# A change to a kernel

A Trainium2 kernel in raw Bass. Each change is traced through the code before it is run; then its result is given, and at the end why.

## The inputs

From the reference program:

~~~python
kernel_name = 'mk_macaron_d2_jaxref_r8_0972d0'
~~~

The reference program's inputs, by name, type and shape:

~~~text
L0_attn_u: float32 [1, 2048, 512]
L0_attn_Lambda_ri: float32 [64, 2]
L0_attn_p_ri: float32 [64, 2]
L0_attn_q_ri: float32 [64, 2]
L0_attn_Vc_ri: float32 [64, 64, 2]
L0_attn_Ct_ri: float32 [1, 64, 2]
L0_attn_Bp: float32 [64, 1]
L0_attn_D: float32 [1]
L0_attn_log_step: float32 [1]
L0_ffn_qweight: int32 [512, 384]
L0_ffn_weight_scale: float32 [512, 1]
L0_ffn_weight_zero_point: float32 [512, 1]
L0_ffn_bias: float32 [512]
L1_attn_Lambda_ri: float32 [64, 2]
L1_attn_p_ri: float32 [64, 2]
L1_attn_q_ri: float32 [64, 2]
L1_attn_Vc_ri: float32 [64, 64, 2]
L1_attn_Ct_ri: float32 [1, 64, 2]
L1_attn_Bp: float32 [64, 1]
L1_attn_D: float32 [1]
L1_attn_log_step: float32 [1]
L1_ffn_W_gate: float32 [1376, 512]
L1_ffn_W_up: float32 [1376, 512]
L1_ffn_W_down: float32 [512, 1376]
~~~

## The kernel

This version passes the check below. Parts that the changes do not touch are left out, as marked.

~~~python
from contextlib import ExitStack
from dataclasses import dataclass
import numpy as np
import concourse.bass as bass
from concourse import mybir
F32 = mybir.dt.float32
F32R = mybir.dt.float32r
I32 = mybir.dt.int32
ALU = mybir.AluOpType
ACT = mybir.ActivationFunctionType
AX = mybir.AxisListType
P = 128
ROWS = 2048
D = 512
# ... lines 15 to 18 left out
KT = D // P
FT = (F + P - 1) // P
CONST_COLUMNS = 5
BLK = 4
STATS_AHEAD, RSTD_AHEAD, NORM_AHEAD, XT_AHEAD = 7, 6, 5, 4
LN_SLOTS = 8
XT_SLOTS = 4
EMB_SLOTS = 2
UNITS = 4
UTILES = 8
STEPS = UNITS * FT
# ... lines 30 to 37 stand in the diff
READS = 7
HALF = KT // 2
(LAM_R, LAM_I, P_R, P_I, Q_R, Q_I, CT_R, CT_I, LOGSTEP, D_0, D_1) = range(11)
# ... lines 41 to 56 left out
def plan_items():
    items, last, counts = [], {}, {"light": 0, "prep": 0}
# ... lines 59 to 61 left out
        last[tile] = ("light", n + 1)
        counts["light"] = n + 1
    def prep(tile):
        items.append(Item("prep", 0, tile, counts["prep"], last[tile]))
        counts["prep"] += 1
    def ffn(u):
        for half in range(2):
            for r in range(BLK):
                last[unit_tile(u, half, r)] = ("ffn", UTILES * u + BLK * half + r + 1)
    for t in range(TILES):
# ... lines 72 to 78 stand in the diff
            prep(p)
    before_units = len(items)
    starts = {0: before_units}
    for t in range(UTILES, TILES):
# ... lines 83 to 85 left out
    for t in range(UTILES):
# ... lines 87 to 91 left out
    for t in range(UTILES, TILES):
        light("conv", 1, t)
    for t in range(UTILES, TILES):
        prep(t)
    starts[3] = len(items)
    return items, before_units, starts
# ... lines 98 to 111 stand in the diff
    if u == 0:
        return [n for n in range(PRE) if ITEMS[n].kind == "prep" and ITEMS[n].number // 2 == pair]
    n = UNIT_ITEMS[u - 1] + EMBEDDED[u - 1] + 2 * s
# ... lines 115 to 117 left out
def tp_bank(n):
    if n < PRE:
# ... lines 120 to 126 left out
def build(nc, x_in, params, qweight, qshift, qrows, qbias, wgu, wdown, cos_in, sin_in, omega_in, table_in, out):
    with ExitStack() as ctx:
        cursor = [(nc.sbuf_base + 255) // 256 * 256]
        def overlay(name, shape, dt, at):
            return nc.alloc_sbuf_tensor_at(name, shape, dt, offset=at)
        def nbytes(shape):
            return (int(np.prod(shape[1:])) * 4 + 31) // 32 * 32
        def sb(name, shape, dt):
            at = cursor[0]
            cursor[0] += nbytes(shape)
            return overlay(name, shape, dt, at), at
        def sem(name):
            return ctx.enter_context(nc.semaphore(name))
# ... lines 140 to 149 stand in the diff
        XEl, _ = sb("xt_embedded_lo", [P, KT, EMB_SLOTS, P], F32R)
        H1, h1_at = sb("second_hidden", [P, FT, D], F32)
        TOE1h, _ = sb("toeplitz_1_hi", [P, D], F32R)
        TOE1l, _ = sb("toeplitz_1_lo", [P, D], F32R)
        SNAP, snap_at = sb("snapshots", [P, 3, D], F32)
        GU, _ = sb("gate_up", [P, 3, D], F32)
        TMP1, tmp1_at = sb("pair_work", [P, 3, D], F32)
        LN, _ = sb("normalised", [P, LN_SLOTS, D], F32)
        ident, _ = sb("identity", [P, P], F32)
        bnst, _ = sb("bn_stats", [P, LN_SLOTS, 6], F32)
        mv, _ = sb("mean_var", [P, LN_SLOTS, 2], F32)
        veps, _ = sb("var_eps", [P, LN_SLOTS, 1], F32)
        rstd, _ = sb("rstd", [P, LN_SLOTS, 1], F32)
        nmr, _ = sb("minus_mean_rstd", [P, LN_SLOTS, 1], F32)
        minus_mean, _ = sb("minus_mean", [P, LN_SLOTS, 1], F32)
# ... lines 165 to 172 stand in the diff
        XG = [overlay(f"pair_second_{i}", [P, 2, P], F32, at + 1024) for i, at in enumerate((snap_at, tmp1_at))]
        TS = [overlay(f"pair_sums_{i}", [P, 4, 2, P], F32, at + 2048) for i, at in enumerate((snap_at, tmp1_at))]
        XTh = overlay("xt_hi", [P, KT, XT_SLOTS, P], F32R, r_at)
        XTl = overlay("xt_lo", [P, KT, XT_SLOTS, P], F32R, r_at + 4 * KT * XT_SLOTS * P)
        Qh = overlay("dequant_hi", [P, KT, D], F32R, h1_at)
        Ql = overlay("dequant_lo", [P, KT, D], F32R, h1_at + 4 * KT * D)
        biasB = overlay("half_bias", [P, D], F32, h1_at + 8 * KT * D)
        TOE0h = overlay("toeplitz_0_hi", [P, D], F32R, h1_at + 8 * KT * D + 4 * D)
# ... lines 181 to 183 left out
        sc = [op_at]
        def scratch(name, shape, dt=F32):
# ... lines 186 to 205 left out
        part = scratch("numer_parts", [P, 4, 2])
# ... lines 207 to 215 left out
        fold = scratch("folded_roots", [P, 6, HALF, 2])
        tw = scratch("twist_tmp", [P, 2, P])
# ... lines 218 to 224 stand in the diff
            return front[(7 * k + product) % 2]
        params_in = sem("params_in")
# ... lines 227 to 268 left out
        bias_added = sem("bias_added")
        acc_ready = sem("acc_ready")
# ... lines 271 to 283 stand in the diff
        snap_done = sem("snapshot_done")
        front_read = sem("front_read")
# ... lines 286 to 313 left out
        def wait_pass(eng, q):
            if q % FT == FT - 1:
                eng.wait_ge(down_ready, (q // FT + 1) * BLK)
            else:
                eng.wait_ge(pass_done, q // FT * (FT - 1) + q % FT + 1)
# ... lines 319 to 339 left out
        def rstd_step(pool, n):
            slot = n % LN_SLOTS
            pool.wait_ge(stats_ready, n + 1)
            nc.gpsimd.tensor_tensor(minus_mean[:, slot, :], mv[:, slot, 0:1], consts[:, 2:3], ALU.mult
                                    ).then_inc(mean_negated, 1)
            nc.gpsimd.tensor_tensor(veps[:, slot, :], mv[:, slot, 1:2], consts[:, 0:1], ALU.add).then_inc(eps_added, 1)
            pool.wait_ge(eps_added, n + 1)
            nc.gpsimd.tensor_tensor(rstd[:, slot, :], veps[:, slot, :], consts[:, 1:2], ALU.pow).then_inc(rstd_made, 1)
            pool.wait_ge(rstd_made, n + 1)
            pool.wait_ge(mean_negated, n + 1)
            nc.gpsimd.tensor_tensor(nmr[:, slot, :], minus_mean[:, slot, :], rstd[:, slot, :], ALU.mult
                                    ).then_inc(rstd_ready, 1)
        def norm_step(act, n):
            slot = n % LN_SLOTS
            if n >= LN_SLOTS:
                act.wait_ge(transposed, n - LN_SLOTS + 1)
            act.wait_ge(rstd_ready, n + 1)
            nc.scalar.activation(LN[:, slot, :], x_tile(ITEMS[n].tile), ACT.Identity, bias=nmr[:, slot, :],
                                 scale=rstd[:, slot, :]).then_inc(norm_done, 1)
        def transpose_step(pe, n):
            pe.wait_ge(norm_done, n + 1)
            o = front[tp_bank(n)]
            for j in range(KT):
                last = nc.tensor.transpose(o[:, j * P:(j + 1) * P], LN[:, n % LN_SLOTS, j * P:(j + 1) * P], ident[:])
            last.then_inc(transposed, 1)
        def bank(n):
            return front[tp_bank(n)][:, :].rearrange("p (j r) -> p j r", j=KT)
        def xt_hi_step(act, n):
            hi, _, slots = xt_buffers(n)
# ... lines 369 to 372 left out
            nc.scalar.activation(hi, bank(n), ACT.Copy).then_inc(xt_hi_done, 1)
        def xt_lo_step(dve, n):
            hi, lo, _ = xt_buffers(n)
            dve.wait_ge(xt_hi_done, ITEMS[n].number + 1)
            nc.vector.tensor_tensor(lo, bank(n), hi.bitcast(F32), ALU.subtract).then_inc(xt_ready, 1)
        def update_step(dve, n):
            dve.wait_ge(acc_ready, ITEMS[n].number + 1)
            xt = x_tile(ITEMS[n].tile)
            nc.vector.tensor_tensor(xt, sum_bank(n)[:], xt, ALU.add).then_inc(light_updated, 1)
        def operand(t, first, last, s):
            return t[:, first:last, :, s * P:(s + 1) * P]
        def pair_copies(act, pair):
            s, w = pair % BLK, pair % 2
            a, b = pair_items(pair)
            act.wait_ge(transposed, b + 1)
            if pair >= 2:
                act.wait_ge(pair_step, 4 * (pair - 1))
            if pair >= BLK and s == 0:
                act.wait_ge(front_read, READS * FT * (pair // BLK))
            nc.scalar.activation(XF[w][:], bank(a)[:, 0:2, :], ACT.Copy).then_inc(pair_copied, 1)
            nc.scalar.activation(XG[w][:], bank(b)[:, 0:2, :], ACT.Copy).then_inc(pair_copied, 1)
            nc.scalar.activation(operand(OPh, B11, B21 + 1, s), bank(a).rearrange("p (h j) r -> p h j r", h=2), ACT.Copy
                                 ).then_inc(pair_hi, 1)
            nc.scalar.activation(operand(OPh, B22, B22 + 1, s), bank(b)[:, 2:4, :].unsqueeze(1), ACT.Copy
                                 ).then_inc(pair_hi, 1)
        def pair_sums(dve, pair):
            w = pair % 2
            a, b = pair_items(pair)
            t1, t2, t3, t4 = (TS[w][:, i, :, :] for i in range(4))
            base = 4 * pair
            dve.wait_ge(pair_copied, 2 * pair + 2)
            dve.wait_ge(pair_hi, 2 * pair + 2)
            if pair >= 2:
                dve.wait_ge(sums_lo, pair - 1)
            nc.vector.tensor_tensor(t1, bank(b)[:, 0:2, :], XF[w][:], ALU.subtract).then_inc(pair_step, 1)
            nc.vector.tensor_tensor(t3, bank(b)[:, 2:4, :], XG[w][:], ALU.subtract).then_inc(pair_step, 1)
            dve.wait_ge(pair_step, base + 1)
            nc.vector.tensor_tensor(t2, bank(b)[:, 2:4, :], t1, ALU.subtract).then_inc(pair_step, 1)
            dve.wait_ge(pair_step, base + 3)
            nc.vector.tensor_tensor(t4, bank(a)[:, 2:4, :], t2, ALU.subtract).then_inc(pair_step, 1)
        def pair_lows(dve, pair):
            s = pair % BLK
            a, b = pair_items(pair)
            nc.vector.tensor_tensor(operand(OPl, B11, B21 + 1, s), bank(a).rearrange("p (h j) r -> p h j r", h=2),
                                    operand(OPh, B11, B21 + 1, s).bitcast(F32), ALU.subtract).then_inc(pair_lo, 1)
            nc.vector.tensor_tensor(operand(OPl, B22, B22 + 1, s), bank(b)[:, 2:4, :].unsqueeze(1),
                                    operand(OPh, B22, B22 + 1, s).bitcast(F32), ALU.subtract).then_inc(pair_lo, 1)
        def sums_hi_step(act, pair):
            act.wait_ge(pair_step, 4 * pair + 4)
            nc.scalar.activation(operand(OPh, T1, T4N + 1, pair % BLK), TS[pair % 2][:], ACT.Copy).then_inc(sums_hi, 1)
        def sums_lo_step(pool, pair):
            pool.wait_ge(sums_hi, pair + 1)
            nc.gpsimd.tensor_tensor(operand(OPl, T1, T4N + 1, pair % BLK), TS[pair % 2][:],
                                    operand(OPh, T1, T4N + 1, pair % BLK).bitcast(F32), ALU.subtract
                                    ).then_inc(sums_lo, 1)
        def wait_pair_banks(eng, pair):
# ... lines 429 to 470 stand in the diff
            def load_first_x(h):
                two = slice(2 * h, 2 * h + 2)
                sp.dma_start(X[:, two, :], x_v[:, two, :]).then_inc(x_first_in[h], 16)
            def load_quantised(j):
                sp.dma_start(qraw[:, j, :], qweight[:, j, :]).then_inc(quant_in[j], 16)
            load_first_x(0)
            sp.dma_start(qsh[:], qshift).then_inc(rows_in, 16)
            sp.dma_start(zsB[:], qrows.partition_broadcast(P)).then_inc(rows_in, 16)
            load_quantised(0)
            sp.dma_start(ident[:], table_in[:, IDENT:IDENT + P]).then_inc(ident_in, 16)
# ... lines 481 to 483 left out
            sp.dma_start(X[:, BLK:2 * BLK, :], x_v[:, BLK:2 * BLK, :]).then_inc(x_in_sem[1], 16)
            sp.dma_start(biasB[:], qbias.partition_broadcast(P)).then_inc(bias_in, 16)
            sp.dma_start(om[:], omega_in.partition_broadcast(P)).then_inc(omega_in_sem, 16)
            sp.dma_start(tab[:], table_in).then_inc(tables_in, 16)
            sp.dma_start(X[:, 2 * BLK:3 * BLK, :], x_v[:, 2 * BLK:3 * BLK, :]).then_inc(x_in_sem[2], 16)
# ... lines 489 to 520 stand in the diff
                    load_down(PASSES * u + FT + j + WD_RING)
                    if u >= 2 and j == 3:
                        store(u, 0, 0, BLK)
            for r in range(BLK):
                store(3, 1, r, r + 1)
            sp.wait_ge(stored, 16 * (3 + BLK))
        @block.gpsimd
        def _(pool):
            TT = nc.gpsimd.tensor_tensor
            values = (EPS, -0.5, -1.0, float(np.e), 2.0)
            for i, value in enumerate(values):
# ... lines 532 to 555 left out
            for j in range(KT):
                pool.wait_ge(dequant_hi, j + 1)
                TT(Ql[:, j, :], wq[:, j, :], Qh[:, j, :].bitcast(F32), ALU.subtract).then_inc(dequant_split, 1)
# ... lines 559 to 592 left out
            for n in range(PRE):
                if ITEMS[n].kind == "quant":
                    bias_step(n)
                if n + RSTD_AHEAD < PRE:
                    rstd_step(pool, n + RSTD_AHEAD)
                if n == NUMERATORS_AT:
                    numerators()
                if n == 2:
                    pool.wait_ge(den_squared, 2)
                    TT(mag[:], mag[:], tmp[:], ALU.add).then_inc(mag_ready, 1)
                if n in range(4, 4 + KT):
# ... lines 604 to 611 stand in the diff
                pool.wait_ge(silu_done, 2 * k + 2)
                pool.wait_ge(front_read, READS * k + C22)
                if u:
                    pool.wait_ge(hid_ready, PASSES * (u - 1) + FT + f + 1)
                TT(H1[:, f, :], g1, u1, ALU.mult).then_inc(h1_made, 1)
            for u in range(UNITS):
                for f in range(FT):
# ... lines 619 to 636 stand in the diff
                act.wait_ge(coef_ready, 1)
                act.wait_ge(omega_in_sem, 16)
                nc.scalar.activation(den_r[:], om[:, 0, :], ACT.Copy, scale=small[:, 1:2]).then_inc(den_scaled, 1)
                nc.scalar.activation(den_i[:], om[:, 2, :], ACT.Copy, scale=small[:, 8:9]).then_inc(den_scaled, 1)
# ... lines 641 to 644 left out
            def toe_round(layer):
                act.wait_ge(toe_ready, layer + 1)
                nc.scalar.activation(TOEh[layer][:], toe[:, layer, :], ACT.Copy).then_inc(toe_hi, 1)
            def dequant_round(j):
                act.wait_ge(dequant_ready, j + 1)
                nc.scalar.activation(Qh[:, j, :], wq[:, j, :], ACT.Copy).then_inc(dequant_hi, 1)
# ... lines 651 to 653 left out
            nc.scalar.activation(zsB[:, 1, :], zsB[:, 1, :], ACT.Copy, scale=0.5).then_inc(scale_halved, 1)
# ... lines 655 to 663 left out
            nc.scalar.activation(biasB[:], biasB[:], ACT.Copy, scale=0.5).then_inc(bias_ready, 1)
            den_scale()
            for n in range(PRE):
# ... lines 667 to 669 left out
                elif m < PRE and second_of_pair(m):
                    pair_copies(act, ITEMS[m].number // 2)
                if n + NORM_AHEAD < PRE:
                    norm_step(act, n + NORM_AHEAD)
                if n + 3 < PRE and second_of_pair(n + 3):
                    sums_hi_step(act, ITEMS[n + 3].number // 2)
                if n == 1:
                    den_square()
# ... lines 678 to 685 stand in the diff
                nc.scalar.activation(m1, sum_of(k, M1)[:], ACT.Copy).then_inc(snap_done, 1)
            def silu(k, t, read):
                act.wait_ge(front_read, READS * k + read)
                nc.scalar.activation(t, t, ACT.Silu).then_inc(silu_done, 1)
            def hidden_hi(q, src):
                if q >= 2:
                    wait_pass(act, q - 2)
                nc.scalar.activation(Hh[:, q % 2, :], src, ACT.Copy).then_inc(hid_hi, 1)
            def second_hidden_hi(u, j):
                act.wait_ge(h1_made, FT * u + j + 1)
                hidden_hi(PASSES * u + FT + j, H1[:, j, :])
            for u in range(UNITS):
                for f in range(FT):
                    k, q = FT * u + f, PASSES * u + f
                    if f:
# ... lines 701 to 728 stand in the diff
        def _(dve):
            chain = [0]
# ... lines 731 to 734 left out
            V = nc.vector
# ... lines 736 to 744 left out
            V.tensor_reduce(vec[:, :, 0:1], bprod[:], AX.X, ALU.add).then_inc(b_ready, 1)
# ... lines 746 to 771 left out
            def denominators_re():
# ... lines 773 to 775 left out
                V.scalar_tensor_tensor(out=den_r[:], in0=om[:, 2, :], scalar=col(LAM_I), in1=den_r[:],
                                       op0=ALU.mult, op1=ALU.add).then_inc(den_ready, 1)
            def denominators_im():
                V.scalar_tensor_tensor(out=den_i[:], in0=om[:, 1, :], scalar=nli, in1=den_i[:],
                                       op0=ALU.mult, op1=ALU.add).then_inc(den_ready, 1)
# ... lines 781 to 825 left out
            def twist(layer):
                for c in range(HALF):
# ... lines 828 to 833 left out
                    last = V.scalar_tensor_tensor(out=A2[:, layer, c, :], in0=sn, scalar=e, in1=tw[:, 1, :],
# ... lines 835 to 837 left out
                last.then_inc(twisted_ready, 1)
            def strip(layer):
# ... lines 840 to 842 left out
                V.scalar_tensor_tensor(out=toe[:, layer, 0:P], in0=tab[:, IDENT:IDENT + P], scalar=col(D_0 + layer),
                                       in1=toe[:, layer, 0:P], op0=ALU.mult, op1=ALU.add).then_inc(toe_ready, 1)
            def strip_lo(layer):
                dve.wait_ge(toe_hi, layer + 1)
                V.tensor_tensor(TOEl[layer][:], toe[:, layer, :], TOEh[layer][:].bitcast(F32),
                                ALU.subtract).then_inc(toe_split, 1)
            for n in range(PRE):
# ... lines 850 to 877 left out
                    twist(1)
                if n in (14, 15):
# ... lines 880 to 889 stand in the diff
                V.tensor_tensor(out, sum_of(k, product)[:], other, ALU.add).then_inc(front_read, 1)
            def first_gate(k):
                dve.wait_ge(snap_done, k + 1)
# ... lines 893 to 900 stand in the diff
                add(k, M5, T_SUM, g1, u2)
                add(k, M7, U3, u3, u2)
                dve.wait_ge(front_read, READS * k + T_SUM)
                add(k, M7, C22, u1, g1)
            def first_hidden(k):
                dve.wait_ge(front_read, READS * k + U3)
                add(k, M4, C21, u3, u3)
# ... lines 908 to 912 left out
            def hidden_lo(q, src):
                dve.wait_ge(hid_hi, q + 1)
                V.tensor_tensor(Hl[:, q % 2, :], src, Hh[:, q % 2, :].bitcast(F32), ALU.subtract).then_inc(hid_ready, 1)
            def ffn_update(u, half, r):
                dve.wait_ge(down_ready, UTILES * u + BLK * half + r + 1)
                xt = x_tile(unit_tile(u, half, r))
                V.scalar_tensor_tensor(out=xt, in0=acc[r][:], scalar=0.5, in1=xt, op0=ALU.mult, op1=ALU.add
                                       ).then_inc(ffn_updated, 1)
            for u in range(UNITS):
# ... lines 922 to 937 stand in the diff
                        xt_lo_step(dve, embedded_item(u, f - 1))
                    first_hidden(k)
                    second_gate(k)
# ... lines 941 to 957 stand in the diff
        def _(pe):
            T = nc.tensor
# ... lines 960 to 962 left out
            def products(n):
                it = ITEMS[n]
                xth, xtl, _ = xt_buffers(n)
                o_all = sum_bank(n)
                for j in range(KT):
                    if it.kind == "quant":
                        wh, wl, lo = Qh[:, j, :], Ql[:, j, :], 0
                        if it.number < TILES:
                            pe.wait_ge(dequant_split, j + 1)
                    else:
                        wh, wl, lo = TOEh[it.layer][:, 0:D - j * P], TOEl[it.layer][:, 0:D - j * P], j * P
# ... lines 974 to 976 left out
                    last = T.matmul(o, xtl[:, j, :], wh, start=False, stop=(j == KT - 1))
                last.then_inc(acc_ready, 1)
            def cauchy():
                pe.wait_ge(inv_den_ready, 2 * KT)
                pe.wait_ge(numer_ready, 8)
                for c in range(KT):
                    o = acc[2][:, c * 16:(c + 1) * 16]
                    T.matmul(o, Rr[:, c * P:(c + 1) * P], rhs1[:].rearrange("p l e -> p (l e)"), start=True, stop=False)
                    last = T.matmul(o, Ri[:, c * P:(c + 1) * P], rhs2[:].rearrange("p l e -> p (l e)"),
                                    start=False, stop=True)
                last.then_inc(cauchy_ready, 1)
            def toeplitz(layer):
                pe.wait_ge(twisted_ready, layer + 1)
                pe.wait_ge(waves_in, 32)
                for c in range(HALF):
                    T.matmul(acc[2 + layer][:], A1[:, layer, c, :], cosT[:, c, :], start=(c == 0), stop=False)
                    last = T.matmul(acc[2 + layer][:], A2[:, layer, c, :], sinT[:, c, :], start=False,
                                    stop=(c == HALF - 1))
                last.then_inc(toeplitz_sum, 1)
            for n in range(PRE):
# ... lines 997 to 1010 left out
                if n + XT_AHEAD < PRE:
# ... lines 1012 to 1015 left out
                    toeplitz(0)
                    toeplitz(1)
# ... lines 1018 to 1025 stand in the diff
                    elif f == 0 and u:
                        pe.wait_ge(ffn_updated, UTILES * (u - 1) + BLK + r + 1)
                    elif f == 0:
                        pe.wait_ge(light_updated, LIGHTS_BEFORE_UNITS)
                    hh, hl = Hh[:, q % 2, r * P:(r + 1) * P], Hl[:, q % 2, r * P:(r + 1) * P]
                    T.matmul(acc[r][:], hh, wh, start=(f == 0), stop=False)
                    T.matmul(acc[r][:], hh, wl, start=False, stop=False)
                    last = T.matmul(acc[r][:], hl, wh, start=False, stop=(f == FT - 1))
                    if f == FT - 1:
                        last.then_inc(down_ready, 1)
                if f < FT - 1 and rs[-1] == BLK - 1:
                    last.then_inc(pass_done, 1)
# ... lines 1038 to 1063 left out
                for n in pair_items(pair):
                    transpose_step(pe, n)
            ALL = list(range(BLK))
# ... lines 1067 to 1073 stand in the diff
                    last = T.matmul(o, wl, xh, start=False, stop=(j == 1))
                last.then_inc(m_ready, 1)
            for u in range(UNITS):
                for f in range(FT):
# ... lines 1078 to 1084 stand in the diff
                    if k:
                        pe.wait_ge(front_read, READS * (k - 1) + C12)
# ... lines 1087 to 1093 stand in the diff
                    product(k, M5, S1, T1)
                    pe.wait_ge(front_read, READS * k + U2)
                    product(k, M7, S3, T3)
                    if 2 <= f < 2 + EMBEDDED[u]:
# ... lines 1098 to 1100 left out
                    elif f == FT - 1:
                        down(q - 1, ALL[:2])
                    elif f:
# ... lines 1104 to 1109 stand in the diff
                    product(k, M3, S4, B22)
                    if f == FT - 1:
                        down(q - 1, ALL[2:])
                for j in range(-1, FT - 1):
                    if u + 1 < UNITS and j in PAIR_BEFORE_PASS:
                        pair_transposes(BLK * (u + 1) + PAIR_BEFORE_PASS[j])
                    down(PASSES * u + FT + j, ALL)
            down(UNITS * PASSES - 1, ALL)
def constants():
# ... lines 1119 to 1136 left out
    flat = lambda a: rows(a).reshape(P, -1)
# ... lines 1138 to 1143 left out
def layout(inp):
    a = {n: np.asarray(v) for n, v in inp.items()}
    rows = []
    for layer in ("L0", "L1"):
        g = lambda n: a[f"{layer}_attn_{n}"]
        col = lambda v: np.broadcast_to(v.reshape(-1, 1), (NS, 1))
        rows.append(np.concatenate([
            g("Lambda_ri"), g("p_ri"), g("q_ri"), g("Ct_ri").reshape(NS, 2), col(g("log_step")),
            col(a["L0_attn_D"]), col(a["L1_attn_D"]), col(np.zeros(1, np.float32)),
            g("Vc_ri").transpose(0, 2, 1).reshape(NS, 2 * NS),
            np.broadcast_to(g("Bp").reshape(1, NS), (NS, NS))], axis=1))
    k = np.arange(D)
    q = a["L0_ffn_qweight"].T[3 * (k // 4) + np.array([0, 0, 1, 2])[k % 4]]
    pad = FT * P - F
    def blocks(w):
        return np.pad(w.T, ((0, 0), (0, pad))).reshape(KT, P, FT, P).transpose(1, 2, 0, 3)
    gate, up = blocks(a["L1_ffn_W_gate"]), blocks(a["L1_ffn_W_up"])
    wgu = np.concatenate([up[:, :, 0:2], gate[:, :, 0:2], gate[:, :, 2:4], up[:, :, 2:4]], axis=2)
    down = np.pad(a["L1_ffn_W_down"].T, ((0, pad), (0, 0))).reshape(FT, P, D).transpose(1, 0, 2)
    c = np.ascontiguousarray
    return {
        "x_in": c(a["L0_attn_u"]), "params": c(np.concatenate(rows, axis=0)),
        "qweight": c(q.reshape(KT, P, D).transpose(1, 0, 2)),
        "qrows": c(np.stack([a["L0_ffn_weight_zero_point"].reshape(D), a["L0_ffn_weight_scale"].reshape(D)])),
        "qbias": c(a["L0_ffn_bias"]), "wgu": c(wgu.reshape(P, FT, -1)), "wdown": c(down),
    } | constants()
_INS = ["x_in", "params", "qweight", "qshift", "qrows", "qbias", "wgu", "wdown", "cos_in", "sin_in", "omega_in",
        "table_in"]
def kernel(**inputs):
# ... lines 1173 to 1176 left out
    args = [nc.dram_tensor(n, arrays[n].shape, mybir.dt.from_np(arrays[n].dtype), kind="ExternalInput").ap()
            for n in _INS]
    args.append(nc.dram_tensor("out", (1, ROWS, D), F32, kind="ExternalOutput").ap())
# ... lines 1180 to 1182 left out
~~~

## The check

Each version is built for the chip and then run in the instruction-level simulator with its race detector on. The run must end, and the outputs must be finite and agree with the reference within bounds. A version can fail by a data race, a semaphore race, a deadlock, NaN or inf, wrong values, a read of memory that it has not written, or a refusal by the build. The simulator fills memory that was never written with NaN and refuses most reads of bytes that still belong to an earlier tile.

## Change 1, to the kernel above

~~~diff
--- before.py
+++ after.py
@@ -30,8 +30,10 @@
 PASSES = 2 * FT
 WD_RING = 3
 HALF_D = D // 2
-A11, A12, A22, S1, S2, S3, S4 = range(7)
-A21_RAW = 0
+S4, A22, A11, A12, S2, S1, S3 = range(7)
+A21_RAW = S4
+RAW_BLOCKS = 4
+FIRST_OPERANDS, LAST_OPERANDS = (A11, S3 + 1), (S4, A22 + 1)
 B11, B21, B22, T1, T2, T3, T4N = range(7)
 M1, M2, M6, M5, M7, M4, M3 = range(1, 8)
 C11, U2, T_SUM, U3, C22, C21, C12 = range(1, 8)
@@ -72,7 +74,7 @@
         light("quant", 0, t)
     for t in range(TILES):
         light("conv", 0, t)
-    after = {8: (0, 1), 10: (2, 3), 11: (4, 5), 12: (6, 7)}
+    after = {UTILES - 1 + p: (p,) for p in range(UTILES)}
     for t in range(TILES):
         light("quant", 0, t)
         for p in after.get(t, ()):
@@ -98,14 +100,13 @@
 ITEMS, PRE, UNIT_ITEMS = plan_items()
 LIGHTS_BEFORE_UNITS = 3 * TILES
 EMBEDDED = {0: 0, 1: UTILES, 2: UTILES, 3: 0}
-LN_OF_STEP = {u: {f: [] for f in range(FT)} for u in range(UNITS)}
+STATS_OF_STEP = {u: {f: [] for f in range(FT)} for u in range(UNITS)}
 for _u in range(UNITS - 1):
     for _e in range(EMBEDDED[_u]):
-        LN_OF_STEP[_u][_e].append(UNIT_ITEMS[_u] + _e)
-    for _s in range(BLK):
-        _f = 7 + _s if EMBEDDED[_u] else 3 + _s
-        for _i in range(2):
-            LN_OF_STEP[_u][_f].append(UNIT_ITEMS[_u] + EMBEDDED[_u] + 2 * _s + _i)
+        STATS_OF_STEP[_u][_e].append(UNIT_ITEMS[_u] + _e)
+    for _p in range(UTILES):
+        _f = 7 + _p // 2 if EMBEDDED[_u] else 1 + _p
+        STATS_OF_STEP[_u][_f].append(UNIT_ITEMS[_u] + EMBEDDED[_u] + _p)
 PAIR_BEFORE_PASS = {-1: 0, 1: 1, 3: 2, 5: 3}
 def pair_items(pair):
     u, s = pair // BLK, pair % BLK
@@ -140,10 +141,8 @@
         X, _ = sb("x_rows", [P, TILES, D], F32)
         OPh, op_at = sb("row_operands_hi", [P, 7, 2, D], F32R)
         OPl, _ = sb("row_operands_lo", [P, 7, 2, D], F32R)
-        Wh, _ = sb("weight_operands_hi", [P, 2, 7, 2, P], F32R)
-        Wl, wl_at = sb("raw_and_weight_operands_lo", [P, 2, 8, 2, P], F32R)
-        WDh, _ = sb("down_hi", [P, WD_RING, D], F32R)
-        WDl, wdl_at = sb("down_lo", [P, WD_RING, D], F32R)
+        W, w_at = sb("weight_operands", [P, 2, 2, 7, 2 * P], F32R)
+        WD, wd_at = sb("down_weights", [P, WD_RING, 2, D], F32R)
         Hh, r_at = sb("hidden_hi", [P, 2, D], F32R)
         Hl, _ = sb("hidden_lo", [P, 2, D], F32R)
         XEh, _ = sb("xt_embedded_hi", [P, KT, EMB_SLOTS, P], F32R)
@@ -165,8 +164,10 @@
         consts, _ = sb("constant_columns", [P, CONST_COLUMNS], F32)
         silu_warm, _ = sb("silu_of_a_constant", [P, 1], F32)
         assert cursor[0] <= nc.sbuf_usable_end, (cursor[0], nc.sbuf_usable_end)
-        Wr = overlay("raw_weights", [P, 2, 8, 2, P], F32, wl_at)
-        WDr = overlay("raw_down", [P, WD_RING, D], F32, wdl_at)
+        Wr = overlay("raw_weights", [P, 2, 2, 7, 2 * P], F32, w_at)
+        WDr = overlay("raw_down", [P, WD_RING, 2, D], F32, wd_at)
+        saved_w = nc.dram_tensor("saved_weights", (FT, P, 2, 7, 2 * P), F32R).ap()
+        saved_wd = nc.dram_tensor("saved_down", (FT, P, 2, D), F32R).ap()
         m1, u2, u3 = SNAP[:, 0, :], SNAP[:, 1, :], SNAP[:, 2, :]
         g0, u1, g1 = GU[:, 0, :], GU[:, 1, :], GU[:, 2, :]
         XF = [overlay(f"pair_first_{i}", [P, 2, P], F32, at) for i, at in enumerate((snap_at, tmp1_at))]
@@ -218,7 +219,7 @@
         A1 = scratch("twisted_1", [P, 2, HALF, P])
         A2 = scratch("twisted_2", [P, 2, HALF, P])
         toe = scratch("toeplitz_f32", [P, 2, D])
-        assert sc[0] <= wl_at
+        assert sc[0] <= w_at + 4 * 7 * 2 * P
         front = [ctx.enter_context(nc.psum_tensor(f"front{i}", [P, D], F32)) for i in range(4)]
         acc = [ctx.enter_context(nc.psum_tensor(f"acc{i}", [P, D], F32)) for i in range(BLK)]
         def sum_of(k, product):
@@ -271,13 +272,15 @@
         stored = sem("stored")
         light_updated = sem("light_updated")
         ffn_updated = sem("ffn_updated")
-        w_in = [sem("w_in_even"), sem("w_in_odd")]
+        w_in = [sem("w_raw_in_even"), sem("w_raw_in_odd")]
+        w_first_in = [sem("w_first_in_even"), sem("w_first_in_odd")]
+        w_last_in = [sem("w_last_in_even"), sem("w_last_in_odd")]
+        w_saved = [sem("w_saved_even"), sem("w_saved_odd")]
+        wd_saved = [sem(f"wd_saved_{i}") for i in range(WD_RING)]
         wd_in = [sem(f"wd_in_{i}") for i in range(WD_RING)]
         w_step = sem("weight_sums")
-        w_raw_hi = sem("weight_raw_hi")
-        w_sum_hi = sem("weight_sum_hi")
-        w_raw_ready = sem("weight_raw_ready")
-        w_sum_ready = sem("weight_sum_ready")
+        w_hi = sem("weight_hi")
+        w_ready = sem("weight_ready")
         wd_hi = sem("down_weight_hi")
         wd_ready = sem("down_weight_ready")
         m_ready = sem("product_ready")
@@ -429,42 +432,47 @@
             eng.wait_ge(pair_lo, 2 * pair + 2)
         def second_of_pair(n):
             return n < PRE and ITEMS[n].kind == "prep" and ITEMS[n].number % 2 == 1
-        def flat(t, k, first, last):
-            return t[:, k % 2, first:last, :, :].rearrange("p o j c -> p (o j c)")
-        def weight_raw_hi(act, k):
-            act.wait_ge(w_in[k % 2], 16 * (k // 2 + 1))
-            nc.scalar.activation(flat(Wh, k, A11, A22 + 1), flat(Wr, k, 1, 4), ACT.Copy
-                                 ).then_inc(w_raw_hi, 1)
-        def weight_sums(dve, k):
-            raw = lambda i: flat(Wr, k, i, i + 1)
+        HI, LO = 0, 1
+        def flat(t, k, part, first, last):
+            return t[:, k % 2, part, first:last, :].rearrange("p o c -> p (o c)")
+        def weight_hi(act, k, first, last):
+            if first == A22:
+                act.wait_ge(w_in[k % 2], 16 * (k // 2 + 1))
+            else:
+                act.wait_ge(w_step, 4 * k + 4)
+            nc.scalar.activation(flat(W, k, HI, first, last), flat(Wr, k, LO, first, last), ACT.Copy).then_inc(w_hi, 1)
+        def weight_hi_raw(act, k):
+            weight_hi(act, k, A22, A12 + 1)
+        def weight_hi_sums(act, k):
+            weight_hi(act, k, S2, S3 + 1)
+            weight_hi(act, k, S4, S4 + 1)
+        def raw_block(k, i):
+            return flat(Wr, k, LO, i, i + 1)
+        def weight_sums_a(dve, k):
             dve.wait_ge(w_in[k % 2], 16 * (k // 2 + 1))
-            nc.vector.tensor_tensor(raw(1 + S1), raw(A21_RAW), raw(1 + A22), ALU.add).then_inc(w_step, 1)
-            nc.vector.tensor_tensor(raw(1 + S3), raw(1 + A11), raw(A21_RAW), ALU.subtract).then_inc(w_step, 1)
-            dve.wait_ge(w_step, 4 * k + 1)
-            nc.vector.tensor_tensor(raw(1 + S2), raw(1 + S1), raw(1 + A11), ALU.subtract).then_inc(w_step, 1)
+            nc.vector.tensor_tensor(raw_block(k, S1), raw_block(k, A21_RAW), raw_block(k, A22), ALU.add).then_inc(w_step, 1)
+            nc.vector.tensor_tensor(raw_block(k, S3), raw_block(k, A11), raw_block(k, A21_RAW), ALU.subtract
+                                    ).then_inc(w_step, 1)
+        def weight_sums_b(dve, k):
+            dve.wait_ge(w_step, 4 * k + 2)
+            nc.vector.tensor_tensor(raw_block(k, S2), raw_block(k, S1), raw_block(k, A11), ALU.subtract
+                                    ).then_inc(w_step, 1)
             dve.wait_ge(w_step, 4 * k + 3)
-            nc.vector.tensor_tensor(raw(1 + S4), raw(1 + A12), raw(1 + S2), ALU.subtract).then_inc(w_step, 1)
-        def weight_sum_hi(act, k):
-            act.wait_ge(w_step, 4 * k + 4)
-            nc.scalar.activation(flat(Wh, k, S1, S4 + 1), flat(Wr, k, 1 + S1, 2 + S4), ACT.Copy
-                                 ).then_inc(w_sum_hi, 1)
-        def weight_raw_lo(dve, k):
-            dve.wait_ge(w_raw_hi, k + 1)
+            nc.vector.tensor_tensor(raw_block(k, S4), raw_block(k, A12), raw_block(k, S2), ALU.subtract
+                                    ).then_inc(w_step, 1)
+        def weight_lows(dve, k):
             dve.wait_ge(w_step, 4 * k + 4)
-            nc.vector.tensor_tensor(flat(Wl, k, 1, 4), flat(Wr, k, 1, 4),
-                                    flat(Wh, k, A11, A22 + 1).bitcast(F32), ALU.subtract).then_inc(w_raw_ready, 1)
-        def weight_sum_lo(pool, k):
-            pool.wait_ge(w_sum_hi, k + 1)
-            nc.gpsimd.tensor_tensor(flat(Wl, k, 1 + S1, 2 + S4), flat(Wr, k, 1 + S1, 2 + S4),
-                                    flat(Wh, k, S1, S4 + 1).bitcast(F32), ALU.subtract).then_inc(w_sum_ready, 1)
+            for i, (first, last) in enumerate(((A22, A12 + 1), (S2, S3 + 1), (S4, S4 + 1))):
+                dve.wait_ge(w_hi, 3 * k + i + 1)
+                nc.vector.tensor_tensor(flat(W, k, LO, first, last), flat(Wr, k, LO, first, last),
+                                        flat(W, k, HI, first, last).bitcast(F32), ALU.subtract).then_inc(w_ready, 1)
         def down_weight_hi(act, q):
             act.wait_ge(wd_in[q % WD_RING], 16 * (q // WD_RING + 1))
-            nc.scalar.activation(WDh[:, q % WD_RING, :], WDr[:, q % WD_RING, :], ACT.Copy
-                                 ).then_inc(wd_hi, 1)
+            nc.scalar.activation(WD[:, q % WD_RING, HI, :], WDr[:, q % WD_RING, LO, :], ACT.Copy).then_inc(wd_hi, 1)
         def down_weight_lo(pool, q):
             pool.wait_ge(wd_hi, q + 1)
-            nc.gpsimd.tensor_tensor(WDl[:, q % WD_RING, :], WDr[:, q % WD_RING, :],
-                                    WDh[:, q % WD_RING, :].bitcast(F32), ALU.subtract).then_inc(wd_ready, 1)
+            nc.gpsimd.tensor_tensor(WD[:, q % WD_RING, LO, :], WDr[:, q % WD_RING, LO, :],
+                                    WD[:, q % WD_RING, HI, :].bitcast(F32), ALU.subtract).then_inc(wd_ready, 1)
         @block.sync
         def _(sp):
             sp.dma_start(par[:], params).then_inc(params_in, 16)
@@ -489,32 +497,70 @@
             sp.dma_start(cosT[:], cos_in).then_inc(waves_in, 16)
             sp.dma_start(sinT[:], sin_in).then_inc(waves_in, 16)
             sp.dma_start(X[:, 3 * BLK:4 * BLK, :], x_v[:, 3 * BLK:4 * BLK, :]).then_inc(x_in_sem[3], 16)
-            def load_weights(k):
+            def load_raw(k):
+                if k >= 2:
+                    sp.wait_ge(m_ready, 7 * (k - 1))
+                    sp.wait_ge(w_saved[k % 2], 16 * (k // 2))
+                sp.dma_start(Wr[:, k % 2, LO, 0:RAW_BLOCKS, :].rearrange("p o c -> p (o c)"), wgu[:, k, :]
+                             ).then_inc(w_in[k % 2], 16)
+            def save_weights(k):
+                sp.wait_ge(w_ready, 3 * (k + 1))
+                sp.dma_start(saved_w[k].rearrange("p h o c -> p (h o c)"),
+                             W[:, k % 2].rearrange("p h o c -> p (h o c)")).then_inc(w_saved[k % 2], 16)
+            def load_split(k, operands, product, arrived):
                 if k >= STEPS:
                     return
-                if k >= 2:
-                    sp.wait_ge(m_ready, 7 * (k - 1))
-                sp.dma_start(Wr[:, k % 2, 0:4, :, :].rearrange("p o j c -> p (o j c)"),
-                             wgu[:, k % FT, :]).then_inc(w_in[k % 2], 16)
+                f, o = k % FT, slice(*operands)
+                sp.wait_ge(m_ready, 7 * (k - 2) + product)
+                if k - 2 < FT:
+                    sp.wait_ge(w_saved[k % 2], 16 * ((k - 2) // 2 + 1))
+                if k < 2 * FT:
+                    sp.wait_ge(w_saved[f % 2], 16 * (f // 2 + 1))
+                sp.dma_start(W[:, k % 2, :, o, :].rearrange("p h o c -> p h (o c)"),
+                             saved_w[f][:, :, o, :].rearrange("p h o c -> p h (o c)")).then_inc(arrived[k % 2], 16)
             def load_down(q):
                 if q >= UNITS * PASSES:
                     return
+                f = q % FT
                 if q >= WD_RING:
                     wait_pass(sp, q - WD_RING)
-                sp.dma_start(WDr[:, q % WD_RING, :], wdown[:, q % FT, :]).then_inc(wd_in[q % WD_RING], 16)
+                    if q - WD_RING < FT:
+                        sp.wait_ge(wd_saved[q % WD_RING], 16 * (q // WD_RING))
+                if q < FT:
+                    sp.dma_start(WDr[:, q % WD_RING, LO, :], wdown[:, f, :]).then_inc(wd_in[q % WD_RING], 16)
+                else:
+                    if q < 2 * FT:
+                        sp.wait_ge(wd_saved[f % WD_RING], 16 * (f // WD_RING + 1))
+                    sp.dma_start(WD[:, q % WD_RING].rearrange("p h c -> p (h c)"),
+                                 saved_wd[f].rearrange("p h c -> p (h c)")).then_inc(wd_in[q % WD_RING], 16)
+            def save_down(q):
+                sp.wait_ge(wd_ready, q + 1)
+                sp.dma_start(saved_wd[q].rearrange("p h c -> p (h c)"),
+                             WD[:, q % WD_RING].rearrange("p h c -> p (h c)")).then_inc(wd_saved[q % WD_RING], 16)
             def store(u, half, r0, r1):
                 sp.wait_ge(ffn_updated, UTILES * u + BLK * half + r1)
                 tiles = slice(unit_tile(u, half, r0), unit_tile(u, half, r1 - 1) + 1, 2)
                 sp.dma_start(out_v[:, tiles, :], X[:, tiles, :]).then_inc(stored, 16)
             for k in range(2):
-                load_weights(k)
+                load_raw(k)
             for q in range(WD_RING):
                 load_down(q)
+            save_weights(0)
+            save_down(0)
             for u in range(UNITS):
                 for f in range(FT):
-                    if u or f:
+                    k = FT * u + f
+                    if k + 2 >= FT:
+                        load_split(k + 2, FIRST_OPERANDS, M7, w_first_in)
+                    if k:
                         load_down(PASSES * u + f + 2)
-                    load_weights(FT * u + f + 2)
+                    if k + 1 < FT:
+                        save_down(k + 1)
+                        save_weights(k + 1)
+                    if k + 2 < FT:
+                        load_raw(k + 2)
+                    else:
+                        load_split(k + 2, LAST_OPERANDS, M3, w_last_in)
                     if u == 3 and f == 2:
                         store(2, 1, 0, BLK)
                 for j in range(-1, FT - 1):
@@ -604,8 +650,7 @@
                     invert(n - 4)
                 if n + 3 < PRE and second_of_pair(n + 3):
                     sums_lo_step(pool, ITEMS[n + 3].number // 2)
-                if n == PRE - 4:
-                    weight_sum_lo(pool, 0)
+                if n == PRE - 3:
                     down_weight_lo(pool, 0)
             def second_hidden(k):
                 f, u = k % FT, k // FT
@@ -619,18 +664,16 @@
                     k, q = FT * u + f, PASSES * u + f
                     if f:
                         second_hidden(k - 1)
-                    down_weight_lo(pool, q + 1)
-                    if k + 1 < STEPS:
-                        weight_sum_lo(pool, k + 1)
-                    for n in LN_OF_STEP[u][f]:
+                    for n in STATS_OF_STEP[u].get(f - 1, ()):
                         rstd_step(pool, n)
+                    if q + 1 < FT:
+                        down_weight_lo(pool, q + 1)
                 second_hidden(FT * u + FT - 1)
-                for j in range(FT):
-                    q = PASSES * u + FT + j
-                    if q + 1 < UNITS * PASSES:
-                        down_weight_lo(pool, q + 1)
-                    if u + 1 < UNITS and j in (0, 2, 4, 6):
-                        sums_lo_step(pool, BLK * (u + 1) + j // 2)
+                for n in STATS_OF_STEP[u][FT - 1]:
+                    rstd_step(pool, n)
+                if u + 1 < UNITS:
+                    for s in range(BLK):
+                        sums_lo_step(pool, BLK * (u + 1) + s)
         @block.scalar
         def _(act):
             def den_scale():
@@ -678,8 +721,9 @@
                 if n in (13, 14):
                     toe_round(n - 13)
                 if n == PRE - 6:
-                    weight_raw_hi(act, 0)
-                    weight_sum_hi(act, 0)
+                    weight_hi_raw(act, 0)
+                if n == PRE - 4:
+                    weight_hi_sums(act, 0)
                     down_weight_hi(act, 0)
             def snapshot(k):
                 act.wait_ge(m_ready, 7 * k + M1)
@@ -701,28 +745,27 @@
                         silu(k - 1, g1, C12)
                     snapshot(k)
                     silu(k, g0, C11)
-                    if k + 1 < STEPS:
-                        weight_raw_hi(act, k + 1)
-                        weight_sum_hi(act, k + 1)
-                    down_weight_hi(act, q + 1)
+                    if k + 1 < FT:
+                        weight_hi_raw(act, k + 1)
+                    for n in STATS_OF_STEP[u].get(f - 1, ()):
+                        norm_step(act, n)
+                    if k + 1 < FT:
+                        weight_hi_sums(act, k + 1)
+                    if q + 1 < FT:
+                        down_weight_hi(act, q + 1)
                     if 1 <= f <= EMBEDDED[u]:
                         xt_hi_step(act, embedded_item(u, f - 1))
-                    for n in LN_OF_STEP[u][f]:
-                        norm_step(act, n)
                     act.wait_ge(first_made, k + 1)
                     hidden_hi(q, g0)
                 silu(FT * u + FT - 1, g1, C12)
-                if u + 1 < UNITS:
-                    pair_copies(act, BLK * (u + 1))
                 second_hidden_hi(u, 0)
+                for n in STATS_OF_STEP[u][FT - 1]:
+                    norm_step(act, n)
                 for j in range(FT):
-                    q = PASSES * u + FT + j
                     if u + 1 < UNITS and j in (0, 2, 4, 6):
+                        pair_copies(act, BLK * (u + 1) + j // 2)
+                    if u + 1 < UNITS and j in (1, 3, 5, 7):
                         sums_hi_step(act, BLK * (u + 1) + j // 2)
-                    if q + 1 < UNITS * PASSES:
-                        down_weight_hi(act, q + 1)
-                    if u + 1 < UNITS and j in (1, 3, 5):
-                        pair_copies(act, BLK * (u + 1) + (j + 1) // 2)
                     if j + 1 < FT:
                         second_hidden_hi(u, j + 1)
         @block.vector
@@ -880,10 +923,12 @@
                     strip_lo(n - 14)
                 if n in (13, 14):
                     strip(n - 13)
-                if n == PRE - 7:
-                    weight_sums(dve, 0)
+                if n == PRE - 6:
+                    weight_sums_a(dve, 0)
                 if n == PRE - 5:
-                    weight_raw_lo(dve, 0)
+                    weight_sums_b(dve, 0)
+                if n == PRE - 3:
+                    weight_lows(dve, 0)
             def add(k, product, read, out, other):
                 dve.wait_ge(m_ready, 7 * k + product)
                 assert read in (C11, U2, T_SUM, U3, C22, C21, C12)
@@ -893,8 +938,9 @@
                 if k:
                     dve.wait_ge(hid_ready, (k - 1) // FT * PASSES + (k - 1) % FT + 1)
                 add(k, M2, C11, g0, m1)
+            def middle_sums_a(k):
                 add(k, M6, U2, u2, m1)
-            def middle_sums(k):
+            def middle_sums_b(k):
                 dve.wait_ge(front_read, READS * k + U2)
                 if k:
                     dve.wait_ge(h1_made, k)
@@ -922,16 +968,20 @@
                 for f in range(FT):
                     k, q = FT * u + f, PASSES * u + f
                     first_gate(k)
-                    middle_sums(k)
-                    if k + 1 < STEPS:
-                        weight_sums(dve, k + 1)
-                        weight_raw_lo(dve, k + 1)
+                    if k + 1 < FT:
+                        weight_sums_a(dve, k + 1)
+                    middle_sums_a(k)
+                    if k + 1 < FT:
+                        weight_sums_b(dve, k + 1)
+                    middle_sums_b(k)
+                    if k + 1 < FT:
+                        weight_lows(dve, k + 1)
                     if f == 0 and u:
                         for r in range(BLK):
                             ffn_update(u - 1, 1, r)
                     if 2 <= f < 2 + EMBEDDED[u]:
                         update_step(dve, embedded_item(u, f - 2))
-                    for n in LN_OF_STEP[u][f]:
+                    for n in STATS_OF_STEP[u][f]:
                         stats_step(dve, n)
                         aggregate_step(dve, n)
                     if 1 <= f <= EMBEDDED[u]:
@@ -941,17 +991,15 @@
                     hidden_lo(q, g0)
                 q1 = PASSES * u + FT
                 hidden_lo(q1, H1[:, 0, :])
-                if u + 1 < UNITS:
-                    pair_sums(dve, BLK * (u + 1))
                 for r in range(BLK):
                     ffn_update(u, 0, r)
-                if u + 1 < UNITS:
-                    pair_lows(dve, BLK * (u + 1))
-                for j in range(1, FT):
-                    hidden_lo(q1 + j, H1[:, j, :])
-                    if u + 1 < UNITS and j in (2, 4, 6):
+                for j in range(FT):
+                    if u + 1 < UNITS and j in (0, 2, 4, 6):
                         pair_sums(dve, BLK * (u + 1) + j // 2)
+                    if u + 1 < UNITS and j in (1, 3, 5, 7):
                         pair_lows(dve, BLK * (u + 1) + j // 2)
+                    if j + 1 < FT:
+                        hidden_lo(q1 + j + 1, H1[:, j + 1, :])
             for r in range(BLK):
                 ffn_update(UNITS - 1, 1, r)
         @block.tensor
@@ -1018,8 +1066,11 @@
             def down(q, rs):
                 u, half, f = q // PASSES, q % PASSES // FT, q % FT
                 pe.wait_ge(hid_ready, q + 1)
-                pe.wait_ge(wd_ready, q + 1)
-                wh, wl = WDh[:, q % WD_RING, :], WDl[:, q % WD_RING, :]
+                if q < FT:
+                    pe.wait_ge(wd_ready, q + 1)
+                else:
+                    pe.wait_ge(wd_in[q % WD_RING], 16 * (q // WD_RING + 1))
+                wh, wl = WD[:, q % WD_RING, HI, :], WD[:, q % WD_RING, LO, :]
                 for r in rs:
                     if f == 0 and half:
                         pe.wait_ge(ffn_updated, UTILES * u + r + 1)
@@ -1067,7 +1118,7 @@
             def product(k, which, a, b):
                 o = sum_of(k, which)[:]
                 for j in range(2):
-                    wh, wl = Wh[:, k % 2, a, j, :], Wl[:, k % 2, 1 + a, j, :]
+                    wh, wl = (W[:, k % 2, part, a, j * P:(j + 1) * P] for part in (HI, LO))
                     xh, xl = OPh[:, b, j, :], OPl[:, b, j, :]
                     T.matmul(o, wh, xh, start=(j == 0), stop=False)
                     T.matmul(o, wh, xl, start=False, stop=False)
@@ -1078,7 +1129,10 @@
                     k, q = FT * u + f, PASSES * u + f
                     if f == 0:
                         pe.wait_ge(pair_lo, 2 * BLK * (u + 1))
-                    pe.wait_ge(w_raw_ready, k + 1)
+                    if k < FT:
+                        pe.wait_ge(w_ready, 3 * k + 1)
+                    else:
+                        pe.wait_ge(w_first_in[k % 2], 16 * ((k - FT) // 2 + 1))
                     if k:
                         pe.wait_ge(front_read, READS * (k - 1) + C21)
                     product(k, M1, A11, B11)
@@ -1087,7 +1141,8 @@
                     product(k, M2, A12, B21)
                     if f == 0:
                         pe.wait_ge(sums_lo, BLK * (u + 1))
-                    pe.wait_ge(w_sum_ready, k + 1)
+                    if k < FT:
+                        pe.wait_ge(w_ready, 3 * k + 3)
                     pe.wait_ge(snap_done, k + 1)
                     product(k, M6, S2, T2)
                     pe.wait_ge(front_read, READS * k + C11)
@@ -1104,6 +1159,8 @@
                         down(q - 1, ALL)
                     if 1 <= f <= EMBEDDED[u]:
                         embedded_transposes(embedded_item(u, f - 1))
+                    if k >= FT:
+                        pe.wait_ge(w_last_in[k % 2], 16 * ((k - FT) // 2 + 1))
                     pe.wait_ge(front_read, READS * k + T_SUM)
                     product(k, M4, A22, T4N)
                     pe.wait_ge(front_read, READS * k + C22)
~~~

### Trace

Step 1. Hunks in order.
- Indices: `S4, A22, A11, A12, S2, S1, S3 = range(7)`, `A21_RAW = S4`, `RAW_BLOCKS = 4`, two operand ranges.
- `after`: preps go singly after quant tiles 7 to 14.
- `STATS_OF_STEP` replaces `LN_OF_STEP`.
- Buffers: `W` and `WD` merge hi and lo; `Wr`/`WDr` overlay them; `saved_w`, `saved_wd` are in DRAM; the scratch assert changes.
- Semaphores: `w_first_in`, `w_last_in`, `w_saved`, `wd_saved`, `w_hi`, `w_ready`.
- Helpers: weight sums per 256-column block, in place; highs and lows per range of blocks.
- SP: raw loads, saves and split reloads.
- Pool, ACT, DVE: splits only for the first FT steps; statistics and pair work move.
- PE: `down`, `product` and the step loop get new operands and waits.
- `layout` has no hunk.

Step 2. Index constants. S4=0, A22=1, A11=2, A12=3, S2=4, S1=5, S3=6. The raw matrices therefore occupy blocks 0 to 3 as [A21, A22, A11, A12]. Do the bytes loaded there come in that order? The load is `sp.dma_start(Wr[:, k % 2, LO, 0:RAW_BLOCKS, :]..., wgu[:, k, :])`, a straight run of 1024 columns. The host builds them by `wgu = np.concatenate([up[:, :, 0:2], gate[:, :, 0:2], gate[:, :, 2:4], up[:, :, 2:4]], axis=2)`. Block 0 receives up01, block 1 gate01, block 2 gate23, block 3 up23.

Step 3. The old meaning fixes what each name must hold. Before, raw block `1 + A11` was block 1 = gate01, `1 + A12` block 2 = gate23, `1 + A22` block 3 = up23, and `A21_RAW` block 0 = up01. Now A22 reads gate01, A11 reads gate23 and A12 reads up23. Only A21 is right. Does some later line permute them back? `raw_block(k, i)` is `flat(Wr, k, LO, i, i + 1)`, with no permutation. `weight_hi_raw` copies A22 to A12+1, that is 1:4 into 1:4. `product` uses `W[:, k % 2, part, a, ...]` directly. Nothing permutes.

Step 4. Could the products absorb the exchange? For k=0, `product(k, M1, A11, B11)` gives gate23·x01 and `product(k, M2, A12, B21)` gives up23·x23. `add(k, M2, C11, g0, m1)` sums them, where gate01·x01 + gate23·x23 is needed. The row operands are unchanged: B11 and B21 still come from `bank(a)` split by h. C11 is thus a finite but unrelated sum, and it goes through Silu into every first hidden block. The weighted sums S1 = up01+gate01 and so on are equally misformed. All four units use the same weights.

Step 5. Does another failure come before the output comparison? Space: W takes 2·2·7·256·4 = 28672 bytes, against 14336+16384 = 30720 before; WD keeps 12288. The total falls. The scratch limit becomes w_at+7168, exactly the end of slot 0 HI; the early raw DMA starts at that byte. Several scratch allocations are left out, so the assert cannot be evaluated.

Step 6. In-place sums. S4 overwrites A21. Both A21 readers, S1 and S3, have completed at `w_step` 4k+2, and the S4 instruction waits on 4k+3. The low of A22..A12 waits for `w_step` 4k+4 and `w_hi` 3k+1, so sums and the high copy have read first. Highs 3k+2 and 3k+3 protect the other two ranges. No race there.

Step 7. Raw reuse and saving, FT = 11 as the step tables imply (`7 + _p // 2` reaches 10; F itself is left out). `load_raw(2)` waits m_ready 7 and `w_saved[0]` 16; `save_weights(0)` is issued before it after w_ready 3. `load_raw(10)` waits m_ready 63 and `w_saved[0]` 80, which saves 0,2,4,6,8 supply. Each save is awaited before the next save of its parity, so full counts are unambiguous, as the Trainium skill's DMA page requires with its one-semaphore-per-slot advice.

Step 8. Split reload. For k=11 the first part overwrites blocks 2:7 of slot 1 after m_ready 7·9+5 = 68. The products on those blocks, M1, M2, M6, M5, M7, are numbers 1 to 5. The last part waits 70, past M4 and M3. `w_saved[1]` ≥ 80 covers saves 1,3,5,7,9; `w_saved[0]` ≥ 16 covers the DRAM source. PE waits `w_first_in[1]` 16 and `w_last_in[1]` 16. k=12 also waits `w_saved[0]` 96, after save 10. k=43: PE needs 16·17 on slot 1; loads 11,13,...,43 are 17. Counts close.

Step 9. Down ring. q=3 waits pass 0 and `wd_saved[0]` 16. q=11 waits `wd_saved[2]` 48 from saves 2,5,8, and PE expects `wd_in[2]` 64 from loads 2,5,8,11. q=21 needs `wd_saved[1]` 64 from 1,4,7,10. SP never waits on something issued behind itself: save_down(k+1) precedes the need, and the first part of load_split(11) at k=9 needs, beside saves issued earlier, only step 9's M7, whose weights are already split.

Step 10. Pre-unit items. Quant tiles 0..7 sit at 32..39, prep p at 40+2p. Statistics of prep 0 run at iteration 33, after tile 0's update at 32; prep 7 at 54 runs at 47 with tile 7's update at 39. The pair members now straddle one light item. The lines of `tp_bank` and of the PE release waits for these are left out; `pair_items` finds members by number, so spacing itself does not break it.

Step 11. Unit statistics. In u=1 prep p is at f=7+p//2; tiles 6,7 at f=10 are updated at f=8,9. The norm of prep 0 at f=8 waits for `transposed` of embedded item 0, done at f=1. Norms at f=10 follow before `pair_copies`, which needs the transposes before pass -1; those need norm_done and the `xt_ready` and `light_updated` of the light items. DVE, ACT and PE advance in matching j order: ACT copies pair at j=0, DVE sums at j=0, ACT high sums at j=1, Pool lows after. No cycle appears.

Step 12. Operands. Weight lows write SBUF from SBUF on DVE; Pool touches no PSUM; float32r saves and loads keep one dtype, so HWDGE needs no cast.

Step 13. Weighing. The printed lines show sound ordering for the new save and reload scheme; the remaining doubt is the unseen scratch total and bank choice. The permuted raw blocks are certain on every schedule: `layout` still delivers A21, A11, A12, A22 where the kernel reads A21, A22, A11, A12. The values stay finite. The forecast is a run that ends with outputs away from the reference.

Verdict before the run: it gives wrong values (chance of passing: 3 in 100).

### Result

The version was refused by the build.

~~~text
ValueError: only gpsimd can initiate dmas that cast (dtypes that differ, or float32r to float32r), but attempted to cast in_=AP(tensor=SBTensorHandle(name='weight_operands_52', shape=VecI64([128, 2, 2, 7, 256]), dtype=dt.float32r, base_partition=0, manual_sbuf_range=(106752, 135424), manual_base_name='weight_operands', donated_from=None), offset=0, ap=[[7168, 128], [1, 3584]], const_val=None, runtime_checks=(), dep_tracking_offset=None) to out=AP(tensor=DRamTensorHandle(name='saved_weights', shape=VecI64([11, 128, 2, 7, 256]), dtype=dt.float32r, base_partition=0, manual_sbuf_range=None, manual_base_name=None, donated_from=None), offset=0, ap=[[3584, 128], [1, 3584]], const_val=None, runtime_checks=(), dep_tracking_offset=None)
  line 1237, in kernel: build(nc, *args)
  line 476, in build: @block.sync
  line 548, in _: save_weights(0)
  line 508, in save_weights: sp.dma_start(saved_w[k].rearrange("p h o c -> p (h o c)"),
~~~

## Trying a fix

The message refuses a DMA on the sync queue: `save_weights(0)` copies `weight_operands`, float32r, to `saved_weights`, also float32r. Such a pair counts as a cast, which only gpsimd may issue. Step 12 took the equal dtypes for a plain copy. The change set this off by declaring `saved_w` and `saved_wd` as F32R and moving `W` and `WD` directly; `save_down`, `load_split` and the reload in `load_down` repeat it. The stored values are already rounded, so a byte copy is enough: F32 DRAM tensors and the existing F32 overlays `Wr` and `WDr` supply it, with no change of queue or order. Behind the refusal waits the fault of steps 2 to 4: `layout` sends up01, gate01, gate23, up23, while blocks 0 to 3 are named A21, A22, A11, A12. The host order has to become up01, up23, gate01, gate23.

~~~diff
--- before.py
+++ after.py
@@ -167,6 +167,6 @@
         Wr = overlay("raw_weights", [P, 2, 2, 7, 2 * P], F32, w_at)
         WDr = overlay("raw_down", [P, WD_RING, 2, D], F32, wd_at)
-        saved_w = nc.dram_tensor("saved_weights", (FT, P, 2, 7, 2 * P), F32R).ap()
-        saved_wd = nc.dram_tensor("saved_down", (FT, P, 2, D), F32R).ap()
+        saved_w = nc.dram_tensor("saved_weights", (FT, P, 2, 7, 2 * P), F32).ap()
+        saved_wd = nc.dram_tensor("saved_down", (FT, P, 2, D), F32).ap()
         m1, u2, u3 = SNAP[:, 0, :], SNAP[:, 1, :], SNAP[:, 2, :]
         g0, u1, g1 = GU[:, 0, :], GU[:, 1, :], GU[:, 2, :]
@@ -507,5 +507,5 @@
                 sp.wait_ge(w_ready, 3 * (k + 1))
                 sp.dma_start(saved_w[k].rearrange("p h o c -> p (h o c)"),
-                             W[:, k % 2].rearrange("p h o c -> p (h o c)")).then_inc(w_saved[k % 2], 16)
+                             Wr[:, k % 2].rearrange("p h o c -> p (h o c)")).then_inc(w_saved[k % 2], 16)
             def load_split(k, operands, product, arrived):
                 if k >= STEPS:
@@ -517,5 +517,5 @@
                 if k < 2 * FT:
                     sp.wait_ge(w_saved[f % 2], 16 * (f // 2 + 1))
-                sp.dma_start(W[:, k % 2, :, o, :].rearrange("p h o c -> p h (o c)"),
+                sp.dma_start(Wr[:, k % 2, :, o, :].rearrange("p h o c -> p h (o c)"),
                              saved_w[f][:, :, o, :].rearrange("p h o c -> p h (o c)")).then_inc(arrived[k % 2], 16)
             def load_down(q):
@@ -532,10 +532,10 @@
                     if q < 2 * FT:
                         sp.wait_ge(wd_saved[f % WD_RING], 16 * (f // WD_RING + 1))
-                    sp.dma_start(WD[:, q % WD_RING].rearrange("p h c -> p (h c)"),
+                    sp.dma_start(WDr[:, q % WD_RING].rearrange("p h c -> p (h c)"),
                                  saved_wd[f].rearrange("p h c -> p (h c)")).then_inc(wd_in[q % WD_RING], 16)
             def save_down(q):
                 sp.wait_ge(wd_ready, q + 1)
                 sp.dma_start(saved_wd[q].rearrange("p h c -> p (h c)"),
-                             WD[:, q % WD_RING].rearrange("p h c -> p (h c)")).then_inc(wd_saved[q % WD_RING], 16)
+                             WDr[:, q % WD_RING].rearrange("p h c -> p (h c)")).then_inc(wd_saved[q % WD_RING], 16)
             def store(u, half, r0, r1):
                 sp.wait_ge(ffn_updated, UTILES * u + BLK * half + r1)
@@ -1216,5 +1216,5 @@
         return np.pad(w.T, ((0, 0), (0, pad))).reshape(KT, P, FT, P).transpose(1, 2, 0, 3)
     gate, up = blocks(a["L1_ffn_W_gate"]), blocks(a["L1_ffn_W_up"])
-    wgu = np.concatenate([up[:, :, 0:2], gate[:, :, 0:2], gate[:, :, 2:4], up[:, :, 2:4]], axis=2)
+    wgu = np.concatenate([up[:, :, 0:2], up[:, :, 2:4], gate[:, :, 0:2], gate[:, :, 2:4]], axis=2)
     down = np.pad(a["L1_ffn_W_down"].T, ((0, pad), (0, 0))).reshape(FT, P, D).transpose(1, 0, 2)
     c = np.ascontiguousarray
~~~

All four saved-weight transfers become F32 to F32 over the same bytes, because `Wr` and `WDr` share the start, shape and strides of `W` and `WD`. Semaphores and counts stay as they are, and the new host order matches the block names. The scratch assert was already passed, since the build reached the sync block. The risks left are the unseen bank choice for preps that straddle a light item and any check on how float32r operands are produced. Chance of passing: 68 in 100.

The patched version read memory that it had not written, or went out of bounds.

~~~text
RuntimeError: Attempt to read data for sbuf tensor raw_weights_74 (id: 31) accessed memory that's potentially conflicting with
  - weight_operands_52 (line 132, 
~~~

### A second try, on top of the first

The run shows that the first fault is gone, since the cast refusal no longer appears; the first patch fell short in its choice of view. The message, cut after `weight_operands_52 (line 132,`, refuses a read through `raw_weights_74` of bytes held by `weight_operands_52`. `save_weights` is the likely reader: `weight_hi` and `weight_lows` write both halves through `W`, while the patched save reads them through the overlay `Wr`, which is another tensor. `save_down` repeats it with `WD` and `WDr`, and both reloads have the mirror form: they write through the overlay, and `product` and `down` read through `W` and `WD`. A repair can keep the tensor and change only the element type. `.bitcast(F32)` on `W` and `WD`, as the subtractions already use, does so for all four transfers. The raw loads keep `Wr` and `WDr`, through which the splits read.

~~~diff
--- before.py
+++ after.py
@@ -507,5 +507,5 @@
                 sp.wait_ge(w_ready, 3 * (k + 1))
                 sp.dma_start(saved_w[k].rearrange("p h o c -> p (h o c)"),
-                             Wr[:, k % 2].rearrange("p h o c -> p (h o c)")).then_inc(w_saved[k % 2], 16)
+                             W[:, k % 2].rearrange("p h o c -> p (h o c)").bitcast(F32)).then_inc(w_saved[k % 2], 16)
             def load_split(k, operands, product, arrived):
                 if k >= STEPS:
@@ -517,5 +517,5 @@
                 if k < 2 * FT:
                     sp.wait_ge(w_saved[f % 2], 16 * (f // 2 + 1))
-                sp.dma_start(Wr[:, k % 2, :, o, :].rearrange("p h o c -> p h (o c)"),
+                sp.dma_start(W[:, k % 2, :, o, :].rearrange("p h o c -> p h (o c)").bitcast(F32),
                              saved_w[f][:, :, o, :].rearrange("p h o c -> p h (o c)")).then_inc(arrived[k % 2], 16)
             def load_down(q):
@@ -532,10 +532,11 @@
                     if q < 2 * FT:
                         sp.wait_ge(wd_saved[f % WD_RING], 16 * (f // WD_RING + 1))
-                    sp.dma_start(WDr[:, q % WD_RING].rearrange("p h c -> p (h c)"),
+                    sp.dma_start(WD[:, q % WD_RING].rearrange("p h c -> p (h c)").bitcast(F32),
                                  saved_wd[f].rearrange("p h c -> p (h c)")).then_inc(wd_in[q % WD_RING], 16)
             def save_down(q):
                 sp.wait_ge(wd_ready, q + 1)
                 sp.dma_start(saved_wd[q].rearrange("p h c -> p (h c)"),
-                             WDr[:, q % WD_RING].rearrange("p h c -> p (h c)")).then_inc(wd_saved[q % WD_RING], 16)
+                             WD[:, q % WD_RING].rearrange("p h c -> p (h c)").bitcast(F32)
+                             ).then_inc(wd_saved[q % WD_RING], 16)
             def store(u, half, r0, r1):
                 sp.wait_ge(ffn_updated, UTILES * u + BLK * half + r1)
~~~

Each save now reads the tensor that the splits wrote, with all seven blocks of both halves written before `w_ready` reaches 3(k+1), and each reload writes the tensor that the matmuls read. The element type is F32 on both sides, so the cast rule stays satisfied. No count or address moves. The remaining risks are a rule on producers of float32r matmul operands, met by an F32 write, and the left-out bank choice. Chance of passing: 72 in 100.

The patched version passed the check.

The run confirms the four transfers, and with them the scratch total and bank choice that stayed in doubt; the patched version was not run on a chip. The patch cures the fault: the SP copies move already rounded bytes as float32 at both ends, so no cast is left. It gives up no part of the change and no overlap. The new `wgu` order and the reload `.bitcast(F32)` were not tested alone.

## Why change 1 failed

The Trainium skill's DMA page gives the deciding rule: a float32r source is read as float32, so a float32r destination always casts, and a DMA that casts has to be issued from GpSimd. Before the change, the weight and down loads on SP filled only `Wr` and `WDr`, which are float32, and float32r tiles were written by compute instructions. No DMA printed there has a float32r end.

On a chip. The build refuses this version, so no program exists and nothing reaches a chip.

The trace in hindsight. Step 12 went wrong: "float32r saves and loads keep one dtype, so HWDGE needs no cast". It assumed that a cast means two different dtype names. The `F32R` declarations of `saved_w` and `saved_wd`, set against the DMA page, showed the refusal beforehand.

Steps 2 to 4 found a different fault, and it holds by the code; its wrong values were not run. The patched version does not have it: its `wgu` is up01, up23, gate01, gate23. Step 13 ranked this fault first, though a build refusal precedes any values. The recounted numbers in steps 5 and 7 to 10 agree.

The first try's own slip was to read bytes written through `W` by way of its overlay `Wr`. Equal addresses do not make the two one tensor for the simulator, while a bitcast keeps the tensor. The second try moves the same bytes between the same addresses in the same order as the first, so against the first it changes only which tensor the simulator sees; the cast itself was removed by the float32 type at both ends.

To carry over. When a change adds DMAs that save or reload float32r tiles, check every destination dtype: a float32r destination counts as a cast even from a float32r source, and only GpSimd may issue it. Where the bytes are already rounded, a float32 bitcast of the same tensor at each float32r end makes it a plain copy.
